# A change to a kernel

A Trainium2 kernel in raw Bass. Each change is traced through the code before it is run; then its result is given, and at the end why.

## The inputs

From the reference program:

~~~python
kernel_name = 'mk_xattn_seq_d1_seqx_r2_07db13'
_drawn_inputs = setup_inputs
def setup_inputs(seed: int=0):
    np.random.seed(seed)
    _w = jnp.asarray
    def _rec_inputs():
        import jax
        import jax.numpy as jnp
        _rk = jax.random.key(seed)
        x = -7.109e-05 + 0.9999 * jax.random.normal(jax.random.fold_in(_rk, 1), (8, 224, 512), jnp.float32)
        _lenS = 224 - jax.random.randint(jax.random.fold_in(_rk, 7), (8,), 0, max(1, 224 // 4) + 1, jnp.int32)
        _lenS2 = 750 - jax.random.randint(jax.random.fold_in(_rk, 8), (8,), 0, max(1, 750 // 4) + 1, jnp.int32)
        _ctx_1024P = jax.random.normal(jax.random.fold_in(_rk, 11), (8, 16, 512), jnp.float32)
        _ctx_1024c = jax.random.dirichlet(jax.random.fold_in(_rk, 511), 0.3 * jnp.ones((16,), jnp.float32), (8, 750))
        _ctx_1024t = jnp.einsum('bsk,bkd->bsd', _ctx_1024c, _ctx_1024P)
        _ctx_1024t = _ctx_1024t * jax.lax.rsqrt(jnp.mean(jnp.square(_ctx_1024t)) + 1e-12) * 0.953939
        ctx_1024 = -5.72187e-05 + 0.999849 * (_ctx_1024t + 0.3 * jax.random.normal(jax.random.fold_in(_rk, 611), (8, 750, 512), jnp.float32))
        return (x, ctx_1024)
    x, ctx_1024 = _rec_inputs()
    def _L0_xattn_setup():
        import jax, jax.numpy as jnp
        import numpy as np
        TOPK = 10
        NUM_HEADS = 16
        key = jax.random.key(seed)
        ks = jax.random.split(key, 8)
        B, N, S, D = (32, 1024, 1024, 512)
        sc = 1.0 / np.sqrt(D)
        return {'base_hidden': jax.random.normal(ks[0], (B, N, D), jnp.float32), 'scaffold_hidden': jax.random.normal(ks[1], (B, S, D), jnp.float32), 'in_proj_w': jax.random.normal(ks[2], (3 * D, D), jnp.float32) * sc, 'in_proj_b': jax.random.normal(ks[3], (3 * D,), jnp.float32) * 0.02, 'out_w': jax.random.normal(ks[4], (D, D), jnp.float32) * sc, 'out_b': jax.random.normal(ks[5], (D,), jnp.float32) * 0.02, 'score_w': jax.random.normal(ks[6], (1, D), jnp.float32) * sc, 'score_b': jax.random.normal(ks[7], (1,), jnp.float32) * 0.02}
    _L0_xattn_all = _L0_xattn_setup()
    _L0_xattn_in = {k: v for k, v in _L0_xattn_all.items() if k in ('in_proj_w', 'in_proj_b', 'out_w', 'out_b', 'score_w', 'score_b')}
    del _L0_xattn_all
    return {'x': x, 'ctx_1024': ctx_1024, 'L0_xattn_in_proj_w': _L0_xattn_in['in_proj_w'], 'L0_xattn_in_proj_b': _L0_xattn_in['in_proj_b'], 'L0_xattn_out_w': _L0_xattn_in['out_w'], 'L0_xattn_out_b': _L0_xattn_in['out_b'], 'L0_xattn_score_w': _L0_xattn_in['score_w'], 'L0_xattn_score_b': _L0_xattn_in['score_b']}
def setup_inputs(seed=0):
    import zlib
    import numpy as np
    out = dict(_drawn_inputs(seed))
    spreads = {}
    factors = {'L0_xattn_in_proj_b': 8.0, 'L0_xattn_out_b': 8.0}
    for name, (base, spread) in spreads.items():
        noise = np.random.default_rng([zlib.crc32(name.encode()), seed]).standard_normal(out[name].shape)
        drawn = base * np.exp(spread * noise) if base else spread * noise
        out[name] = jnp.asarray(drawn.astype(out[name].dtype))
    for name, factor in factors.items():
        out[name] = (out[name] * factor).astype(out[name].dtype)
    return out
~~~

## The kernel

This version passes the check below. Parts that the changes do not touch are left out, as marked.

~~~python
from contextlib import ExitStack
import concourse.bass as bass
from concourse import mybir
F32 = mybir.dt.float32
I32 = mybir.dt.int32
U32 = mybir.dt.uint32
ALU = mybir.AluOpType
ACT = mybir.ActivationFunctionType
AX = mybir.AxisListType
B, N, D, S = 8, 224, 512, 750
HEADS, TOPK = 16, 10
DH = D // HEADS
P = 128
DT = D // P
HPT = P // DH
S_T = 6
S_P = S // S_T
BANK_T = S_T // 2
X_P = N // 2
HQ = HEADS * TOPK
GROUPS = [(0, 2), (2, B)]
GB = max(b1 - b0 for b0, b1 in GROUPS)
BQ = B * TOPK
SCALE = float(DH) ** -0.5
LOWEST = -3.4028234663852886e38
QK_STEPS = DT
HC = HPT * TOPK
QUAD = 32
# ... lines 29 to 35 stand in the diff
    x_rows = x.rearrange("b n d -> (b n) d")
    out_rows = out.rearrange("b n d -> (b n) d")
    x_pairs = x.rearrange("b (p j) d -> p b j d", j=2)
    out_pairs = out.rearrange("b (p j) d -> p b j d", j=2)
    stack = ExitStack()
    with stack:
        def sb(name, shape, dt=F32):
            return stack.enter_context(nc.sbuf_tensor(name, shape, dt))
        def ps(name, shape):
            return stack.enter_context(nc.psum_tensor(name, shape, F32))
        def sem(name):
            return stack.enter_context(nc.semaphore(name))
        x_sb = sb("x_sb", [X_P, B, 2, D])
        wq_sb = sb("wq_sb", [P, DT, D])
        wk_sb = sb("wk_sb", [P, DT, D])
        wv_sb = sb("wv_sb", [P, DT, D])
        wo_sb = sb("wo_sb", [P, DT, D])
# ... lines 53 to 59 stand in the diff
        ones = sb("ones", [P, P])
# ... lines 61 to 86 stand in the diff
        heads = sb("heads", [P, DT, BQ])
        mix = sb("mix", [P, DT, HEADS, BQ])
        o_T = sb("o_T", [P, DT, BQ])
        y_sb = sb("y_sb", [BQ, D])
        logits_ps = [ps(f"logits_ps{n}", [P, 2, 512]) for n in range(2)]
        mix_ps = [ps(f"mix_ps{n}", [P, 512]) for n in range(2)]
        misc_ps = [ps(f"misc_ps{n}", [P, 512]) for n in range(2)]
# ... lines 94 to 115 stand in the diff
        mix_ready = [sem(f"mix_ready{n}") for n in range(2)]
# ... lines 117 to 126 stand in the diff
            def load_cols(b, n):
                sp.dma_start(ctx_c[n][:, :, :, :], ctx_cols[b, :, :, :, :]).then_inc(ctx_c_in[n], 16)
            def load_rows(b, n):
# ... lines 130 to 133 left out
            def load_x(b0, b1):
                for b in range(b0, b1):
                    sp.dma_start(x_sb[:, b, :, :], x_pairs[:, b, :, :]).then_inc(x_in[b], 16)
            def copy_x(b):
                sp.dma_start(out_pairs[:, b, :, :], x_sb[:, b, :, :]).then_inc(x_copied, 16)
# ... lines 139 to 150 stand in the diff
            sp.wait_ge(logits_done, 1)
            load_cols(2, 0)
            sp.wait_ge(logits_done, 2)
            load_cols(3, 1)
            sp.wait_ge(mix_ready[1], 1)
            load_rows(2, 0)
            sp.wait_ge(mix_ready[1], 2)
            load_rows(3, 1)
            sp.dma_start(wv_sb[:, :, :], wv).then_inc(wv_in, 16)
            sp.dma_start(wo_sb[:, :, :], wo).then_inc(wo_in, 16)
# ... lines 161 to 172 left out
            sp.wait_ge(scattered, 16)
        @block.gpsimd
        def _(pool):
            pool.memset(ident[:, :], 0.0).then_inc(consts_cleared, 1)
            pool.memset(own_batch[:, :, :], 0.0).then_inc(consts_cleared, 1)
            pool.memset(idx_diag[:, :, :], 0.0).then_inc(consts_done, 1)
            pool.wait_ge(consts_cleared, 2)
            pool.affine_select(out=ident[:, :], in_=ident[:, :], compare_op=ALU.not_equal, fill=1.0,
                               base=0, pattern=[[-1, P]], channel_multiplier=1).then_inc(consts_done, 1)
            pool.affine_select(out=own_batch[:, :, :], in_=own_batch[:, :, :], compare_op=ALU.not_equal, fill=1.0,
# ... lines 183 to 209 stand in the diff
                for step in range(QK_STEPS):
                    act.wait_ge(pair_done, step + 1)
                    nc.scalar.activation(
# ... lines 213 to 227 stand in the diff
                    part = probs[n][:, k * BANK_T:(k + 1) * BANK_T, :]
                    nc.scalar.activation(part, part, ACT.Exp, scale=SCALE).then_inc(exp_done, 1)
            def copy_mix(b, half):
                act.wait_ge(mix_ready[half], b + 1)
# ... lines 232 to 247 stand in the diff
                copy_mix(b - 1, 0)
                exponential(b, b % 2)
                copy_mix(b - 1, 1)
# ... lines 251 to 253 left out
        def _(dve):
            def score(b):
                dve.wait_ge(x_in[b], 16)
                for j in range(2):
                    if b:
                        dve.wait_ge(scored, 2 * b + j - 1)
                    nc.vector.tensor_tensor_reduce(
                        out=products[j][:, :], in0=x_sb[:, b, j, :], in1=score_w_sb[:, :], scale=1.0, scalar=0.0,
                        op0=ALU.mult, op1=ALU.add, accum_out=scores[:, j, b:b + 1]).then_inc(scored, 1)
            def link(ins, step):
# ... lines 264 to 278 stand in the diff
                nb = b1 - b0
                dve.wait_ge(topk_step, 6 * g + 4)
                link(nc.vector.max(top[0:nb, 8:16], score_rest[0:nb, :]), 6 * g + 5)
                link(nc.vector.max_index(top_idx[0:nb, 8:16], top[0:nb, 8:16], score_rest[0:nb, :]), 6 * g + 6)
                nc.vector.scalar_tensor_tensor(
                    out=idx_diag[0:nb, g, b0 * TOPK:b1 * TOPK].rearrange("p (b q) -> p b q", q=TOPK),
# ... lines 285 to 307 stand in the diff
                    dve.wait_ge(pair_done, step + 1)
                    nc.vector.tensor_copy(
                        qk[:, b0:b1, step, :].rearrange("p b (e r c) -> p r e b c", e=DT, r=2)[:, 1],
                        pair_ps[step % 2][1][:, 0:HQ // 2 * (b1 - b0)].rearrange("p (e b c) -> p e b c", e=DT, b=b1 - b0))\
                        .then_inc(high_copied, 1)
# ... lines 313 to 323 stand in the diff
                dve.wait_ge(logits_done, b + 1)
# ... lines 325 to 353 stand in the diff
                    dve.wait_ge(mix_ready[1], b - 1)
# ... lines 355 to 361 stand in the diff
                    .then_inc(sum_done, 1)
            def invert():
                dve.wait_ge(den_done, 1)
                nc.vector.reciprocal(inv_sum[:, :, :].rearrange("p e q -> p (e q)"), misc_ps[0][:, 0:DT * BQ]).then_inc(inv_done, 1)
# ... lines 366 to 374 left out
            def finish_output():
                dve.wait_ge(out_b_in, 16)
                for half in range(2):
                    cols = slice(half * (D // 2), (half + 1) * (D // 2))
# ... lines 379 to 414 stand in the diff
            copy_pairs()
            copy_key_dot(1)
            for b in range(2, B):
# ... lines 418 to 422 left out
            finish_heads()
            finish_output()
        @block.tensor
# ... lines 426 to 485 stand in the diff
                pe.wait_ge(shifted, 2 * GROUPS[0][1])
                for step in range(QK_STEPS):
                    if step >= 2:
                        pe.wait_ge(low_copied, step - 1)
                        pe.wait_ge(high_copied, step - 1)
                    elif step == 1:
                        pe.wait_ge(mix_out[0], GROUPS[0][1])
                        pe.wait_ge(mix_out[1], GROUPS[0][1])
                    for e in range(DT):
                        for r in range(2):
                            rows = slice(r * P // 2, (r + 1) * P // 2)
                            last = nc.tensor.matmul(pair_ps[step % 2][r][:, e * w:(e + 1) * w],
                                                    wk_sb[rows, e, step * P:(step + 1) * P],
                                                    q_diag[1][rows, e, :, 2 * r:2 * r + 2, :],
                                                    start=True, stop=True)
                    last.then_inc(pair_done, 1)
            def dot_key_bias(g):
# ... lines 503 to 511 stand in the diff
                pe.wait_ge(sum_done, B)
                for h in range(HPT):
                    last = nc.tensor.matmul(misc_ps[0][h * DH:(h + 1) * DH, 0:DT * BQ], ones[0:S_P, 0:DH],
# ... lines 515 to 520 stand in the diff
                    pe.wait_ge(shifted, 2 * b - 2)
                for t in range(S_T):
                    for f in range(DT):
                        if t * DT + f in between:
                            between[t * DT + f]()
                        last = nc.tensor.matmul(
                            logits_ps[n][0:S_P, t // BANK_T, (t % BANK_T) * HQ:(t % BANK_T + 1) * HQ],
                            ctx_c[n][:, f, t, :], qk[:, b, f, :], start=(f == 0), stop=(f == DT - 1))
                last.then_inc(logits_done, 1)
            def weigh(b, n, between):
                pe.wait_ge(ctx_r_in[n], (b // 2) * 64 + 64)
                pe.wait_ge(exp_done, 2 * b + 2)
# ... lines 533 to 540 stand in the diff
                            at = (2 * half + f) * S_T + t
                            if at in between:
                                between[at]()
                            last = nc.tensor.matmul(mix_ps[half][:, f * HQ:(f + 1) * HQ], ctx_r[n][:, t, c:c + P],
                                                    probs[n][:, t, :], start=(t == 0), stop=(t == S_T - 1))
                    last.then_inc(mix_ready[half], 1)
            def project_values():
                pe.wait_ge(wv_in, 16)
                pe.wait_ge(shifted, 2 * B)
                for half in range(2):
                    pe.wait_ge(mix_out[half], B)
                    for e in range(DT):
                        if e == DT - 1:
                            pe.wait_ge(inv_done, 1)
                        for t in range(2 * half, 2 * half + 2):
                            for h in range(HPT):
                                c = e * P + h * DH
                                last = nc.tensor.matmul(heads_ps[e][h * DH:(h + 1) * DH, 0:BQ], wv_sb[:, t, c:c + DH],
                                                        mix[:, t, e * HPT + h, :],
                                                        start=(t == 0), stop=(t == DT - 1), skip_group_check=True)
                        if half:
                            last.then_inc(o_ps, 1)
            def project_output():
                for half in range(2):
                    cols = slice(half * (D // 2), (half + 1) * (D // 2))
                    for e in range(DT):
                        if half == 0:
                            pe.wait_ge(o_done, e + 1)
# ... lines 569 to 593 stand in the diff
            pe.wait_ge(high_copied, QK_STEPS)
            logits(2, 0, {})
            logits(3, 1, {})
# ... lines 597 to 635 left out
~~~

## The check

Each version is built for the chip and then run in the instruction-level simulator with its race detector on. The run must end, and the outputs must be finite and agree with the reference within bounds. A version can fail by a data race, a semaphore race, a deadlock, NaN or inf, wrong values, a read of memory that it has not written, or a refusal by the build. The simulator fills memory that was never written with NaN and refuses most reads of bytes that still belong to an earlier tile.

## Change 1, to the kernel above

~~~diff
--- before.py
+++ after.py
@@ -29,7 +29,10 @@
 CB = HQ // QUAD
 QUADS = P // QUAD
 QK_UNITS = 2 * QK_STEPS
-WARM_SCORES, WARM_CHOICE, WARM_GATHER = 11, 14, 18
+WARM_SCORES, WARM_CHOICE, WARM_N = 9, 5, 256
+FIRST = GROUPS[0][1]
+PART = 32
+TILE = 64
 CTX_MAIN = 120
 EARLY_COPIES = 5
 def build(nc, x, ctx_rows, ctx_cols, wq, wk, wv, wo, in_bias, out_b, score_w, score_b, out):
@@ -53,7 +56,8 @@
         bias_sb = sb("bias_sb", [P, 3, DT])
         out_b_sb = sb("out_b_sb", [BQ, D])
         score_w_sb = sb("score_w_sb", [X_P, D])
-        score_b_sb = sb("score_b_sb", [GB, 1])
+        score_row = sb("score_row", [1, D])
+        score_b_sb = sb("score_b_sb", [X_P, 1])
         ctx_c = [sb(f"ctx_c{n}", [P, DT, S_T, S_P]) for n in range(2)]
         ctx_r = [sb(f"ctx_r{n}", [S_P, S_T, D]) for n in range(2)]
         ident = sb("ident", [P, P])
@@ -61,26 +65,35 @@
         own_batch = sb("own_batch", [GB, GB, TOPK])
         row_base_i = sb("row_base_i", [GB, len(GROUPS)], I32)
         row_base = sb("row_base", [GB, len(GROUPS)])
+        row_name_i = sb("row_name_i", [X_P, FIRST, 2], I32)
+        row_name = sb("row_name", [X_P, FIRST, 2])
+        one_hot = sb("one_hot", [X_P, FIRST, 2, PART])
+        regroup = sb("regroup", [P, FIRST, TOPK])
+        parts = sb("parts", [P, D])
+        head_mask = sb("head_mask", [P, HPT])
         products = [sb(f"product{j}", [X_P, D]) for j in range(2)]
         scores = sb("scores", [X_P, 2, B])
-        score_rows = sb("score_rows", [GB, N])
+        biased_scores = sb("biased_scores", [X_P, 2, B])
         score_rest = sb("score_rest", [GB, N])
         top = sb("top", [GB, 16])
         top_idx = sb("top_idx", [GB, 16], U32)
         idx_diag = sb("idx_diag", [GB, len(GROUPS), BQ])
-        row_idx = [sb(f"row_idx{g}", [b1 * TOPK, 1], U32) for g, (b0, b1) in enumerate(GROUPS)]
-        picked = [sb(f"picked{g}", [b1 * TOPK, D]) for g, (b0, b1) in enumerate(GROUPS)]
+        row_idx = sb("row_idx", [BQ, 1], U32)
+        picked = sb("picked", [BQ, D])
         picked_T = [sb(f"picked_T{g}", [P, DT, b1 * TOPK]) for g, (b0, b1) in enumerate(GROUPS)]
         q_diag = [sb(f"q_diag{g}", [P, DT, b1 - b0, HPT, TOPK])
                   for g, (b0, b1) in enumerate(GROUPS)]
+        q_sb = [sb(f"q_sb{g}", [P, DT, b1 - b0, TOPK]) for g, (b0, b1) in enumerate(GROUPS)]
         qk = sb("qk", [P, B, QK_STEPS, HQ])
-        key_rep = sb("key_rep", [P, DT, S_P])
-        key_dot = sb("key_dot", [P, B, HQ])
+        key_rep = sb("key_rep", [P, DT, QUAD])
+        key_rows = sb("key_rows", [QUAD, B, DT, HC])
+        key_dot = sb("key_dot", [QUAD, B, CB])
         col_max = sb("col_max", [P, HQ])
         quad_max = sb("quad_max", [P, QUADS, CB])
-        all_max = sb("all_max", [P, CB])
-        max_rows = sb("max_rows", [P, HQ])
-        shift = sb("shift", [S_P, HQ])
+        all_max = sb("all_max", [QUAD, CB])
+        biased_max = sb("biased_max", [QUAD, CB])
+        head_shift = sb("head_shift", [P, CB])
+        shift = sb("shift", [P, HQ])
         probs = [sb(f"probs{n}", [S_P, S_T, HQ]) for n in range(2)]
         prob_sum = sb("prob_sum", [S_P, B, HQ])
         inv_sum = sb("inv_sum", [P, DT, BQ])
@@ -94,22 +107,33 @@
         heads_ps = [misc_ps[1][:, :], logits_ps[1][:, 0, :], logits_ps[1][:, 1, :], misc_ps[0][:, :]]
         fold_ps = mix_ps + misc_ps
         pair_ps = [[logits_ps[1][:, 0, :], logits_ps[1][:, 1, :]], mix_ps]
-        key_ps = [[misc_ps[0], misc_ps[1]], [misc_ps[0], misc_ps[1]]]
+        key_ps = [logits_ps[1][:, 0, :], misc_ps[0][:, :]]
+        score_w_ps = mix_ps[0]
+        scores_ps = [misc_ps[1][0:FIRST, 0:N], misc_ps[1][0:GB, 0:N]]
+        idx_ps = misc_ps[1][0:X_P, N:N + FIRST * TOPK]
+        parts_ps = [logits_ps[0][:, k, 0:D // 2] for k in range(2)]
+        row_idx_ps = logits_ps[0][0:BQ, 1, 0:1]
+        picked_ps = [misc_ps[1], logits_ps[0][:, 0, :]]
+        query_ps = [[logits_ps[1][:, 0, :], logits_ps[1][:, 1, :]], [logits_ps[0][:, 1, :], logits_ps[0][:, 0, :]]]
         x_in = [sem(f"x_in{b}") for b in range(B)]
         score_w_in, score_b_in, bias_in, out_b_in = sem("score_w_in"), sem("score_b_in"), sem("bias_in"), sem("out_b_in")
         wq_in, wk_in, wv_in, wo_in = sem("wq_in"), sem("wk_in"), sem("wv_in"), sem("wo_in")
         ctx_c_in = [sem(f"ctx_c_in{n}") for n in range(2)]
         ctx_r_in = [sem(f"ctx_r_in{n}") for n in range(2)]
         consts_cleared, consts_done, vec_consts = sem("consts_cleared"), sem("consts_done"), sem("vec_consts")
+        regroup_done, mask_done = sem("regroup_done"), sem("mask_done")
+        score_w_ps_done, score_w_done = sem("score_w_ps_done"), sem("score_w_done")
         scored, scores_T, topk_step = sem("scored"), sem("scores_T"), sem("topk_step")
         idx_diag_done, idx_moved, idx_ready = sem("idx_diag_done"), sem("idx_moved"), sem("idx_ready")
-        gathered = [sem(f"gathered{g}") for g in range(len(GROUPS))]
+        idx_spread, hot_done, parts_ps_done, parts_done = sem("idx_spread"), sem("hot_done"), sem("parts_ps_done"), sem("parts_done")
+        gathered = sem("gathered")
         picked_T_ps, picked_T_done = sem("picked_T_ps"), sem("picked_T_done")
-        q_ps, q_done = sem("q_ps"), sem("q_done")
+        q_ps, q_biased, q_done = sem("q_ps"), sem("q_biased"), sem("q_done")
         qk_ps, qk_done = sem("qk_ps"), sem("qk_done")
         pair_done, low_copied, high_copied = sem("pair_done"), sem("low_copied"), sem("high_copied")
-        logits_done, max_step, rows_done, shift_done = sem("logits_done"), sem("max_step"), sem("rows_done"), sem("shift_done")
-        key_rep_done, key_dot_ps, key_dot_done = sem("key_rep_done"), sem("key_dot_ps"), sem("key_dot_done")
+        logits_done, max_step, shift_spread, shift_done = sem("logits_done"), sem("max_step"), sem("shift_spread"), sem("shift_done")
+        key_rep_done, key_rows_done = sem("key_rep_done"), sem("key_rows_done")
+        key_dot_ps, key_dot_done = sem("key_dot_ps"), sem("key_dot_done")
         heads_scaled = sem("heads_scaled")
         shifted, exp_done, sum_done, den_done = sem("shifted"), sem("exp_done"), sem("sum_done"), sem("den_done")
         inv_done = sem("inv_done")
@@ -117,10 +141,6 @@
         mix_out = [sem(f"mix_out{n}") for n in range(2)]
         o_ps, o_done, y_ps, y_done = sem("o_ps"), sem("o_done"), sem("y_ps"), sem("y_done")
         x_copied, scattered = sem("x_copied"), sem("scattered")
-        def scores_from(g):
-            return misc_ps[1][0:GROUPS[0][1], 0:N] if g == 0 else mix_ps[1][0:GROUPS[1][1] - GROUPS[1][0], 0:N]
-        def idx_from(g):
-            return misc_ps[1][0:GROUPS[0][1] * TOPK, N:N + 1] if g == 0 else logits_ps[0][0:BQ, 1, 0:1]
         block = stack.enter_context(nc.Block())
         @block.sync
         def _(sp):
@@ -139,12 +159,11 @@
             load_x(*GROUPS[0])
             sp.dma_start(wq_sb[:, :, :], wq).then_inc(wq_in, 16)
             sp.dma_start(wk_sb[:, :, :], wk).then_inc(wk_in, 16)
-            load_x(GROUPS[1][0], GROUPS[1][0] + 2)
-            sp.wait_ge(gathered[0], 16)
             load_cols(0, 0)
+            load_x(2, 6)
             load_cols(1, 1)
-            load_x(GROUPS[1][0] + 2, B)
             load_rows(0, 0)
+            load_x(6, B)
             load_rows(1, 1)
             for b in range(B):
                 sp.wait_ge(x_in[b], 16)
@@ -183,27 +202,41 @@
                                base=0, pattern=[[-1, GB], [0, TOPK]], channel_multiplier=1).then_inc(consts_done, 1)
             pool.iota(row_base_i[:, :], pattern=[[GROUPS[1][0] * N, len(GROUPS)]], base=0, channel_multiplier=N)\
                 .then_inc(consts_done, 1)
-            def gather(g):
-                pool.wait_ge(idx_ready, g + 1)
-                pool.indirect_dma_start(out=picked[g][:, :], out_offset=None, in_=x_rows,
-                                        in_offset=bass.IndirectOffsetOnAxis(ap=row_idx[g][:, 0:1], axis=0))\
-                    .then_inc(gathered[g], 16)
-            gather(0)
-            gather(1)
+            pool.iota(row_name_i[:, :, :], pattern=[[N, FIRST], [1, 2]], base=0, channel_multiplier=2)\
+                .then_inc(consts_done, 1)
+            pool.memset(one_hot[:, :, :, :], 0.0).then_inc(consts_done, 1)
+            pool.memset(regroup[:, :, :], 0.0).then_inc(regroup_done, 1)
+            pool.memset(head_mask[:, :], 0.0).then_inc(mask_done, 1)
+            for i in range(2 * FIRST):
+                pool.wait_ge(regroup_done, i + 1)
+                pool.affine_select(out=regroup[:, i // 2, :], in_=regroup[:, i // 2, :], compare_op=ALU.not_equal, fill=1.0,
+                                   base=-PART * i, pattern=[[-1, TOPK]], channel_multiplier=1).then_inc(regroup_done, 1)
+            pool.wait_ge(regroup_done, 2 * FIRST + 1)
+            pool.wait_ge(mask_done, 1)
+            for h in range(HPT):
+                pool.memset(head_mask[h * DH:(h + 1) * DH, h:h + 1], 1.0).then_inc(mask_done, 1)
+            pool.wait_ge(idx_ready, 1)
+            pool.indirect_dma_start(out=picked[:, :], out_offset=None, in_=x_rows,
+                                    in_offset=bass.IndirectOffsetOnAxis(ap=row_idx[:, 0:1], axis=0)).then_inc(gathered, 16)
             pool.wait_ge(x_copied, 16 * B)
             pool.wait_ge(y_done, 2)
-            pool.indirect_dma_start(out=out_rows, out_offset=bass.IndirectOffsetOnAxis(ap=row_idx[1][:, 0:1], axis=0),
+            pool.indirect_dma_start(out=out_rows, out_offset=bass.IndirectOffsetOnAxis(ap=row_idx[:, 0:1], axis=0),
                                     in_=y_sb[:, :], in_offset=None).then_inc(scattered, 16)
         @block.scalar
         def _(act):
-            act.dma_start(score_w_sb[:, :], score_w.broadcast_to([X_P, D])).then_inc(score_w_in, 16)
-            act.dma_start(score_b_sb[:, :], score_b.broadcast_to([GB, 1])).then_inc(score_b_in, 16)
+            act.dma_start(score_row[:, :], score_w).then_inc(score_w_in, 16)
+            act.dma_start(score_b_sb[:, :], score_b.broadcast_to([X_P, 1])).then_inc(score_b_in, 16)
             act.dma_start(bias_sb[:, :, :], in_bias).then_inc(bias_in, 16)
+            def copy_score_w():
+                act.wait_ge(score_w_ps_done, 1)
+                nc.scalar.activation(score_w_sb[:, :], score_w_ps[0:X_P, :], ACT.Copy).then_inc(score_w_done, 1)
+            def copy_parts():
+                act.wait_ge(parts_ps_done, 1)
+                nc.scalar.activation(parts[:, 0:D // 2], parts_ps[0], ACT.Copy).then_inc(parts_done, 1)
             def copy_queries(g):
                 b0, b1 = GROUPS[g]
-                picked_ps = misc_ps[1] if g == 0 else logits_ps[0][:, 0, :]
                 act.wait_ge(picked_T_ps, g + 1)
-                nc.scalar.activation(picked_T[g][:, :, :], picked_ps[:, 0:DT * b1 * TOPK]
+                nc.scalar.activation(picked_T[g][:, :, :], picked_ps[g][:, 0:DT * b1 * TOPK]
                                      .rearrange("p (t q) -> p t q", t=DT), ACT.Copy).then_inc(picked_T_done, 1)
             def copy_pairs():
                 b0, b1 = GROUPS[1]
@@ -213,15 +246,12 @@
                         qk[:, b0:b1, step, :].rearrange("p b (e r c) -> p r e b c", e=DT, r=2)[:, 0],
                         pair_ps[step % 2][0][:, 0:HQ // 2 * (b1 - b0)].rearrange("p (e b c) -> p e b c", e=DT, b=b1 - b0),
                         ACT.Copy).then_inc(low_copied, 1)
-            def copy_fold(g):
-                b0, b1 = GROUPS[g]
-                for u in range(QK_UNITS):
-                    half, step = u // QK_STEPS, u % QK_STEPS
-                    act.wait_ge(qk_ps, u + 1)
-                    nc.scalar.activation(
-                        qk[:, b0:b1, step, half * (HQ // 2):(half + 1) * (HQ // 2)].rearrange("p b (e c) -> p e b c", e=2),
-                        fold_ps[u % 4][:, 0:HQ // 2 * (b1 - b0)].rearrange("p (e b c) -> p e b c", e=2, b=b1 - b0),
-                        ACT.Copy).then_inc(qk_done, 1)
+            def copy_fold():
+                for step in range(QK_STEPS):
+                    act.wait_ge(qk_ps, step + 1)
+                    nc.scalar.activation(qk[:, 0:FIRST, step, :].rearrange("p b (e c) -> p e b c", e=DT),
+                                         fold_ps[step][:, 0:HQ * FIRST].rearrange("p (e b c) -> p e b c", e=DT, b=FIRST),
+                                         ACT.Copy).then_inc(qk_done, 1)
             def exponential(b, n):
                 for k in range(2):
                     act.wait_ge(shifted, 2 * b + k + 1)
@@ -232,16 +262,18 @@
                 nc.scalar.activation(mix[:, 2 * half:2 * half + 2, :, b * TOPK:(b + 1) * TOPK],
                                      mix_ps[half][:, 0:2 * HQ].rearrange("p (t h q) -> p t h q", t=2, h=HEADS),
                                      ACT.Copy).then_inc(mix_out[half], 1)
+            copy_score_w()
+            copy_parts()
             copy_queries(0)
-            copy_fold(0)
+            copy_fold()
             act.dma_start(out_b_sb[:, :], out_b.broadcast_to([BQ, D])).then_inc(out_b_in, 16)
             exponential(0, 0)
             copy_mix(0, 0)
             exponential(1, 1)
             copy_mix(0, 1)
             copy_mix(1, 0)
+            copy_mix(1, 1)
             copy_queries(1)
-            copy_mix(1, 1)
             copy_pairs()
             exponential(2, 0)
             for b in range(3, B):
@@ -264,15 +296,16 @@
                 ins.then_inc(topk_step, 1)
                 dve.wait_ge(topk_step, step)
             def choose_eight(g):
-                nb = GROUPS[g][1] - GROUPS[g][0]
+                b0, b1 = GROUPS[g]
+                nb = b1 - b0
+                score_rows = scores_ps[g]
+                dve.wait_ge(scored, 2 * b1)
+                nc.vector.tensor_scalar(biased_scores[:, :, b0:b1], scores[:, :, b0:b1], score_b_sb[:, 0:1], None, ALU.add)\
+                    .then_inc(topk_step, 1)
                 dve.wait_ge(scores_T, g + 1)
-                link(nc.vector.tensor_scalar(
-                    score_rows[0:nb, :].rearrange("b (p j) -> b j p", j=2),
-                    scores_from(g).rearrange("b (j p) -> b j p", j=2), score_b_sb[0:nb, 0:1], None, ALU.add),
-                    6 * g + 1)
-                link(nc.vector.max(top[0:nb, 0:8], score_rows[0:nb, :]), 6 * g + 2)
-                nc.vector.max_index(top_idx[0:nb, 0:8], top[0:nb, 0:8], score_rows[0:nb, :]).then_inc(topk_step, 1)
-                nc.vector.match_replace(score_rest[0:nb, :], top[0:nb, 0:8], score_rows[0:nb, :], LOWEST)\
+                link(nc.vector.max(top[0:nb, 0:8], score_rows), 6 * g + 2)
+                nc.vector.max_index(top_idx[0:nb, 0:8], top[0:nb, 0:8], score_rows).then_inc(topk_step, 1)
+                nc.vector.match_replace(score_rest[0:nb, :], top[0:nb, 0:8], score_rows, LOWEST)\
                     .then_inc(topk_step, 1)
             def choose_rest(g):
                 b0, b1 = GROUPS[g]
@@ -285,23 +318,33 @@
                     in0=top_idx[0:nb, 0:TOPK].unsqueeze(1).broadcast_to([nb, nb, TOPK]),
                     scalar=row_base[0:nb, g:g + 1], in1=own_batch[0:nb, 0:nb, :], op0=ALU.add, op1=ALU.mult)\
                     .then_inc(idx_diag_done, 1)
-            def move_idx(g):
-                dve.wait_ge(idx_moved, g + 1)
-                nc.vector.tensor_copy(row_idx[g][:, :], idx_from(g)).then_inc(idx_ready, 1)
+            def mark_rows():
+                dve.wait_ge(idx_spread, 1)
+                nc.vector.tensor_tensor(
+                    one_hot[:, :, :, 0:TOPK],
+                    idx_ps.rearrange("p (b q) -> p b q", b=FIRST).unsqueeze(2).broadcast_to([X_P, FIRST, 2, TOPK]),
+                    row_name[:, :, :].unsqueeze(3).broadcast_to([X_P, FIRST, 2, TOPK]), ALU.is_equal).then_inc(hot_done, 1)
+            def copy_parts():
+                dve.wait_ge(parts_ps_done, 2)
+                nc.vector.tensor_copy(parts[:, D // 2:D], parts_ps[1]).then_inc(parts_done, 1)
+            def move_idx():
+                dve.wait_ge(idx_moved, 1)
+                nc.vector.tensor_copy(row_idx[:, :], row_idx_ps).then_inc(idx_ready, 1)
             def spread_queries(g):
                 b0, b1 = GROUPS[g]
                 nb = b1 - b0
                 for half in range(2):
-                    q_from = misc_ps[half] if g == 0 else logits_ps[0][:, 1 - half, :]
+                    es = slice(2 * half, 2 * half + 2)
                     dve.wait_ge(q_ps, 2 * g + half + 1)
-                    for h in range(HPT):
-                        rows = slice(h * DH, (h + 1) * DH)
-                        last = nc.vector.tensor_tensor(
-                            q_diag[g][rows, 2 * half:2 * half + 2, :, h, :],
-                            q_from[rows, 0:2 * nb * TOPK].rearrange("p (t b q) -> p t b q", t=2, b=nb),
-                            bias_sb[rows, 0, 2 * half:2 * half + 2].unsqueeze(2).unsqueeze(3)
-                            .broadcast_to([DH, 2, nb, TOPK]), ALU.add)
-                    last.then_inc(q_done, 1)
+                    nc.vector.tensor_tensor(
+                        q_sb[g][:, es, :, :], query_ps[g][half][:, 0:2 * nb * TOPK].rearrange("p (t b q) -> p t b q", t=2, b=nb),
+                        bias_sb[:, 0, es].unsqueeze(2).unsqueeze(3).broadcast_to([P, 2, nb, TOPK]), ALU.add).then_inc(q_biased, 1)
+                    dve.wait_ge(q_biased, 2 * g + half + 1)
+                    nc.vector.tensor_tensor(
+                        q_diag[g][:, es, :, :, :].rearrange("p t b h q -> p (t b) h q"),
+                        q_sb[g][:, es, :, :].rearrange("p t b q -> p (t b) q").unsqueeze(2).broadcast_to([P, 2 * nb, HPT, TOPK]),
+                        head_mask[:, :].unsqueeze(1).unsqueeze(3).broadcast_to([P, 2 * nb, HPT, TOPK]), ALU.mult)\
+                        .then_inc(q_done, 1)
             def copy_pairs():
                 b0, b1 = GROUPS[1]
                 for step in range(QK_STEPS):
@@ -313,11 +356,16 @@
             def copy_key_dot(g):
                 b0, b1 = GROUPS[g]
                 dve.wait_ge(key_dot_ps, g + 1)
-                for k in range(2):
+                for e in range(DT):
                     nc.vector.tensor_copy(
-                        key_dot[0:S_P, b0:b1, 2 * k * HC:2 * (k + 1) * HC].rearrange("p b (e c) -> p e b c", e=2),
-                        key_ps[g][k][0:S_P, 0:2 * HC * (b1 - b0)].rearrange("p (e b c) -> p e b c", e=2, b=b1 - b0))\
-                        .then_inc(key_dot_done, 1)
+                        key_rows[:, b0:b1, e, :],
+                        key_ps[g][e * QUAD:(e + 1) * QUAD, 0:HC * (b1 - b0)].rearrange("p (b c) -> p b c", b=b1 - b0))\
+                        .then_inc(key_rows_done, 1)
+                dve.wait_ge(key_rows_done, DT * (g + 1))
+                nc.vector.tensor_reduce(
+                    key_dot[:, b0:b1, :].rearrange("p b k -> p (b k)"),
+                    key_rows[:, b0:b1, :, :].rearrange("p b e c -> p (b e c)").rearrange("p (k c) -> p k c", c=QUAD),
+                    AX.X, ALU.max, apply_transpose=True).then_inc(key_dot_done, 1)
             def tiles(n):
                 return logits_ps[n][0:S_P, :, 0:BANK_T * HQ].rearrange("p k (t c) -> p k t c", t=BANK_T)
             def find_max(b, n):
@@ -325,29 +373,28 @@
                 nc.vector.tensor_reduce(col_max[0:S_P, :], tiles(n).rearrange("p k t c -> p c k t"), AX.XY, ALU.max)\
                     .then_inc(max_step, 1)
             def find_shift(b):
-                at = 10 * b
-                dve.wait_ge(key_dot_done, 2 if b < GROUPS[0][1] else 4)
+                at = 8 * b
                 dve.wait_ge(max_step, at + 1)
-                nc.vector.tensor_tensor(col_max[0:S_P, :], col_max[0:S_P, :], key_dot[0:S_P, b, :], ALU.add)\
-                    .then_inc(max_step, 1)
-                dve.wait_ge(max_step, at + 2)
                 nc.vector.tensor_reduce(quad_max[:, 0, :], col_max[:, :].rearrange("p (k c) -> p k c", c=QUAD), AX.X, ALU.max,
                                         apply_transpose=True).then_inc(max_step, 1)
-                dve.wait_ge(max_step, at + 3)
+                dve.wait_ge(max_step, at + 2)
                 for q in range(1, QUADS):
                     nc.vector.tensor_copy(quad_max[0:QUAD, q, :], quad_max[q * QUAD:(q + 1) * QUAD, 0, :]).then_inc(max_step, 1)
+                dve.wait_ge(max_step, at + 5)
+                nc.vector.tensor_reduce(all_max[:, :], quad_max[0:QUAD, :, :].rearrange("p q k -> p k q"), AX.X, ALU.max)\
+                    .then_inc(max_step, 1)
+                dve.wait_ge(key_dot_done, 1 if b < GROUPS[0][1] else 2)
                 dve.wait_ge(max_step, at + 6)
-                nc.vector.tensor_reduce(all_max[0:QUAD, :], quad_max[0:QUAD, :, :].rearrange("p q k -> p k q"), AX.X, ALU.max)\
+                nc.vector.tensor_tensor(biased_max[:, :], all_max[:, :], key_dot[:, b, :], ALU.add).then_inc(max_step, 1)
+                dve.wait_ge(max_step, at + 7)
+                nc.vector.tensor_tensor(head_shift[0:QUAD, :], key_dot[:, b, :], biased_max[:, :], ALU.subtract)\
                     .then_inc(max_step, 1)
-                dve.wait_ge(max_step, at + 7)
+                dve.wait_ge(max_step, at + 8)
                 for q in range(1, QUADS):
-                    nc.vector.tensor_copy(all_max[q * QUAD:(q + 1) * QUAD, :], all_max[0:QUAD, :]).then_inc(max_step, 1)
-                dve.wait_ge(max_step, at + 10)
-                nc.vector.transpose(max_rows[:, :].rearrange("p (k c) -> p k c", c=QUAD),
-                                    all_max[:, :].unsqueeze(2).broadcast_to([P, CB, QUAD])).then_inc(rows_done, 1)
-                dve.wait_ge(rows_done, b + 1)
-                nc.vector.tensor_tensor(shift[:, :], key_dot[0:S_P, b, :], max_rows[0:S_P, :], ALU.subtract)\
-                    .then_inc(shift_done, 1)
+                    nc.vector.tensor_copy(head_shift[q * QUAD:(q + 1) * QUAD, :], head_shift[0:QUAD, :]).then_inc(shift_spread, 1)
+                dve.wait_ge(shift_spread, 3 * b + 3)
+                nc.vector.transpose(shift[:, :].rearrange("p (k c) -> p k c", c=QUAD),
+                                    head_shift[:, :].unsqueeze(2).broadcast_to([P, CB, QUAD])).then_inc(shift_done, 1)
             def subtract_max(b, n):
                 dve.wait_ge(shift_done, b + 1)
                 if b >= 2:
@@ -355,7 +402,7 @@
                 for k in range(2):
                     nc.vector.tensor_tensor(
                         probs[n][:, k * BANK_T:(k + 1) * BANK_T, :], tiles(n)[:, k, :, :],
-                        shift[:, :].unsqueeze(1).broadcast_to([S_P, BANK_T, HQ]), ALU.add).then_inc(shifted, 1)
+                        shift[0:S_P, :].unsqueeze(1).broadcast_to([S_P, BANK_T, HQ]), ALU.add).then_inc(shifted, 1)
             def sum_probs(b, n):
                 dve.wait_ge(exp_done, 2 * b + 2)
                 nc.vector.tensor_reduce(prob_sum[:, b, :], probs[n][:, :, :].rearrange("p t c -> p c t"), AX.X, ALU.add)\
@@ -379,36 +426,39 @@
                     dve.wait_ge(y_ps, half + 1)
                     nc.vector.tensor_tensor(y_sb[:, cols], logits_ps[0][0:BQ, half, 0:D // 2], out_b_sb[:, cols],
                                             ALU.add).then_inc(y_done, 1)
-            for g in range(len(GROUPS)):
-                nc.vector.memset(q_diag[g][:, :, :, :, :], 0.0).then_inc(vec_consts, 1)
             nc.vector.memset(ones[:, :], 1.0).then_inc(vec_consts, 1)
-            dve.wait_ge(consts_done, 4)
+            nc.vector.memset(col_max[:, :], LOWEST).then_inc(vec_consts, 1)
+            dve.wait_ge(consts_done, 6)
             nc.vector.tensor_copy(row_base[:, :], row_base_i[:, :]).then_inc(vec_consts, 1)
-            nc.vector.memset(col_max[:, :], LOWEST).then_inc(vec_consts, 1)
-            dve.wait_ge(vec_consts, 5)
-            dve.wait_ge(score_w_in, 16)
+            nc.vector.tensor_copy(row_name[:, :, :], row_name_i[:, :, :]).then_inc(vec_consts, 1)
+            dve.wait_ge(bias_in, 16)
+            nc.vector.tensor_copy(key_rep[:, :, :], bias_sb[:, 1, :].unsqueeze(2).broadcast_to([P, DT, QUAD]))\
+                .then_inc(key_rep_done, 1)
+            dve.wait_ge(vec_consts, 4)
+            dve.wait_ge(score_w_done, 1)
+            dve.wait_ge(score_b_in, 16)
             score(0)
             score(1)
-            dve.wait_ge(score_b_in, 16)
             choose_eight(0)
             choose_rest(0)
-            move_idx(0)
-            dve.wait_ge(bias_in, 16)
-            nc.vector.tensor_copy(key_rep[:, :, :], bias_sb[:, 1, :].unsqueeze(2).broadcast_to([P, DT, S_P]))\
-                .then_inc(key_rep_done, 1)
+            mark_rows()
+            copy_parts()
+            dve.wait_ge(mask_done, 1 + HPT)
             spread_queries(0)
             copy_key_dot(0)
-            for b in range(GROUPS[1][0], B):
+            for b in range(2, 6):
                 score(b)
             find_max(0, 0)
             find_shift(0)
             subtract_max(0, 0)
+            score(6)
+            find_max(1, 1)
+            find_shift(1)
+            subtract_max(1, 1)
+            score(7)
             choose_eight(1)
             choose_rest(1)
-            find_max(1, 1)
-            move_idx(1)
-            find_shift(1)
-            subtract_max(1, 1)
+            move_idx()
             sum_probs(0, 0)
             sum_probs(1, 1)
             spread_queries(1)
@@ -426,60 +476,85 @@
         def _(pe):
             def keep_warm(n):
                 for _ in range(n):
-                    nc.tensor.matmul(logits_ps[1][:, 1, 0:P], ones[:, :], ones[:, :], start=True, stop=True)
+                    nc.tensor.matmul(logits_ps[1][:, 1, 0:WARM_N], ones[:, :], ones[:, 0:1].broadcast_to([P, WARM_N]),
+                                     start=True, stop=True)
+            def spread_score_w():
+                pe.wait_ge(score_w_in, 16)
+                nc.tensor.matmul(score_w_ps[0:X_P, :], ones[0:1, 0:X_P], score_row[:, :], start=True, stop=True)\
+                    .then_inc(score_w_ps_done, 1)
             def transpose_scores(g):
                 b0, b1 = GROUPS[g]
-                pe.wait_ge(scored, 2 * b1)
+                pe.wait_ge(topk_step, 6 * g + 1)
                 for j in range(2):
-                    last = nc.tensor.transpose(scores_from(g)[:, j * X_P:(j + 1) * X_P],
-                                               scores[:, j, b0:b1], ident[0:X_P, 0:X_P])
+                    last = nc.tensor.transpose(scores_ps[g].rearrange("b (p j) -> b j p", j=2)[:, j],
+                                               biased_scores[:, j, b0:b1], ident[0:X_P, 0:X_P])
                 last.then_inc(scores_T, 1)
-            def move_idx(g):
-                pe.wait_ge(idx_diag_done, g + 1)
-                if g:
-                    pe.wait_ge(shifted, 2)
-                for k in range(g + 1):
-                    b0, b1 = GROUPS[k]
-                    last = nc.tensor.matmul(idx_from(g), idx_diag[0:b1 - b0, k, 0:GROUPS[g][1] * TOPK],
-                                            ones[0:b1 - b0, 0:1], start=(k == 0), stop=(k == g))
+            def spread_idx():
+                pe.wait_ge(idx_diag_done, 1)
+                nc.tensor.matmul(idx_ps, ones[0:FIRST, 0:X_P], idx_diag[0:FIRST, 0, 0:FIRST * TOPK], start=True, stop=True)\
+                    .then_inc(idx_spread, 1)
+            def pick_rows():
+                pe.wait_ge(hot_done, 1)
+                for half in range(2):
+                    for b in range(FIRST):
+                        for j in range(2):
+                            at = (2 * b + j) * PART
+                            last = nc.tensor.matmul(parts_ps[half][at:at + PART, :], one_hot[:, b, j, :],
+                                                    x_sb[:, b, j, half * (D // 2):(half + 1) * (D // 2)],
+                                                    start=True, stop=True)
+                    last.then_inc(parts_ps_done, 1)
+            def join_rows():
+                pe.wait_ge(regroup_done, 2 * FIRST + 1)
+                pe.wait_ge(parts_done, 2)
+                for t in range(DT):
+                    for j in range(P // TILE):
+                        last = nc.tensor.matmul(picked_ps[0][j * TILE:(j + 1) * TILE, t * FIRST * TOPK:(t + 1) * FIRST * TOPK],
+                                                parts[:, t * P + j * TILE:t * P + (j + 1) * TILE],
+                                                regroup[:, :, :].rearrange("p b q -> p (b q)"), start=True, stop=True)
+                last.then_inc(picked_T_ps, 1)
+            def move_idx():
+                pe.wait_ge(idx_diag_done, 2)
+                pe.wait_ge(shifted, 2)
+                for k, (b0, b1) in enumerate(GROUPS):
+                    last = nc.tensor.matmul(row_idx_ps, idx_diag[0:b1 - b0, k, :], ones[0:b1 - b0, 0:1],
+                                            start=(k == 0), stop=(k == 1))
                 last.then_inc(idx_moved, 1)
-            def transpose_picked(g):
-                nq = GROUPS[g][1] * TOPK
-                picked_ps = misc_ps[1] if g == 0 else logits_ps[0][:, 0, :]
-                pe.wait_ge(gathered[g], 16)
+            def transpose_picked():
+                pe.wait_ge(gathered, 16)
                 for t in range(DT):
-                    last = nc.tensor.transpose(picked_ps[:, t * nq:(t + 1) * nq], picked[g][:, t * P:(t + 1) * P],
-                                               ident[0:nq, 0:nq])
+                    last = nc.tensor.transpose(picked_ps[1][:, t * BQ:(t + 1) * BQ], picked[:, t * P:(t + 1) * P],
+                                               ident[0:BQ, 0:BQ])
                 last.then_inc(picked_T_ps, 1)
             def project_queries(g):
                 b0, b1 = GROUPS[g]
                 nq = (b1 - b0) * TOPK
                 if g:
-                    pe.wait_ge(idx_ready, 2)
+                    pe.wait_ge(idx_ready, 1)
                 pe.wait_ge(picked_T_done, g + 1)
                 for half in range(2):
-                    q_to = misc_ps[half] if g == 0 else logits_ps[0][:, 1 - half, :]
                     for k in range(2):
                         e = 2 * half + k
                         for t in range(DT):
-                            last = nc.tensor.matmul(q_to[:, k * nq:(k + 1) * nq], wq_sb[:, t, e * P:(e + 1) * P],
-                                                    picked_T[g][:, t, b0 * TOPK:b1 * TOPK], start=(t == 0), stop=(t == DT - 1))
+                            for j in range(P // TILE):
+                                c = e * P + j * TILE
+                                last = nc.tensor.matmul(query_ps[g][half][j * TILE:(j + 1) * TILE, k * nq:(k + 1) * nq],
+                                                        wq_sb[:, t, c:c + TILE], picked_T[g][:, t, b0 * TOPK:b1 * TOPK],
+                                                        start=(t == 0), stop=(t == DT - 1), skip_group_check=True)
                     last.then_inc(q_ps, 1)
             def fold_keys():
-                w = HPT * TOPK * GROUPS[0][1]
-                pe.wait_ge(q_done, 1)
-                for u in range(QK_UNITS):
-                    half, step = u // QK_STEPS, u % QK_STEPS
-                    if u >= 4:
-                        pe.wait_ge(qk_done, u - 3)
-                    if u == 3:
-                        pe.wait_ge(q_done, 2)
-                    for k in range(2):
-                        e = 2 * half + k
-                        last = nc.tensor.matmul(fold_ps[u % 4][:, k * w:(k + 1) * w], wk_sb[:, e, step * P:(step + 1) * P],
-                                                q_diag[0][:, e, :, :, :].rearrange("p b h q -> p (b h q)"),
-                                                start=True, stop=True)
-                    last.then_inc(qk_ps, 1)
+                w = HC * FIRST
+                for half in range(2):
+                    pe.wait_ge(q_done, half + 1)
+                    for step in range(QK_STEPS):
+                        for e in range(2 * half, 2 * half + 2):
+                            for j in range(P // TILE):
+                                c = step * P + j * TILE
+                                last = nc.tensor.matmul(fold_ps[step][j * TILE:(j + 1) * TILE, e * w:(e + 1) * w],
+                                                        wk_sb[:, e, c:c + TILE],
+                                                        q_diag[0][:, e, :, :, :].rearrange("p b h q -> p (b h q)"),
+                                                        start=True, stop=True)
+                        if half:
+                            last.then_inc(qk_ps, 1)
             def fold_pairs():
                 w = HPT // 2 * TOPK * (GROUPS[1][1] - GROUPS[1][0])
                 pe.wait_ge(q_done, 4)
@@ -503,9 +578,8 @@
                 w = HC * (GROUPS[g][1] - GROUPS[g][0])
                 pe.wait_ge(key_rep_done, 1)
                 pe.wait_ge(q_done, 2 * g + 2)
-                pe.wait_ge(qk_done, QK_UNITS)
                 for e in range(DT):
-                    last = nc.tensor.matmul(key_ps[g][e // 2][0:S_P, (e % 2) * w:(e % 2 + 1) * w], key_rep[:, e, :],
+                    last = nc.tensor.matmul(key_ps[g][e * QUAD:(e + 1) * QUAD, 0:w], key_rep[:, e, :],
                                             q_diag[g][:, e, :, :, :].rearrange("p b h q -> p (b h q)"), start=True, stop=True)
                 last.then_inc(key_dot_ps, 1)
             def sum_rows():
@@ -515,6 +589,16 @@
                                             prob_sum[:, :, :].rearrange("p b (e h q) -> p h e b q", e=DT, h=HPT)[:, h],
                                             start=True, stop=True)
                 last.then_inc(den_done, 1)
+            def first_logits():
+                pe.wait_ge(ctx_c_in[0], 16)
+                for f in range(DT):
+                    pe.wait_ge(qk_done, f + 1)
+                    for t in range(S_T):
+                        last = nc.tensor.matmul(
+                            logits_ps[0][0:S_P, t // BANK_T, (t % BANK_T) * HQ:(t % BANK_T + 1) * HQ],
+                            ctx_c[0][:, f, t, :], qk[:, 0, f, :], start=(f == 0 and t % BANK_T == 0), stop=(f == DT - 1),
+                            skip_group_check=True)
+                last.then_inc(logits_done, 1)
             def logits(b, n, between):
                 pe.wait_ge(ctx_c_in[n], (b // 2) * 16 + 16)
                 if b >= 2:
@@ -533,8 +617,6 @@
                 for half in range(2):
                     if b:
                         pe.wait_ge(mix_out[half], b)
-                    elif half:
-                        pe.wait_ge(topk_step, 7)
                     for f in range(2):
                         for t in range(S_T):
                             c = (2 * half + f) * P
@@ -569,25 +651,28 @@
                         last = nc.tensor.matmul(logits_ps[0][0:BQ, half, 0:D // 2], o_T[:, e, :], wo_sb[:, e, cols],
                                                 start=(e == 0), stop=(e == DT - 1))
                     last.then_inc(y_ps, 1)
-            pe.wait_ge(consts_done, 4)
-            pe.wait_ge(vec_consts, 3)
+            pe.wait_ge(vec_consts, 1)
+            spread_score_w()
             keep_warm(WARM_SCORES)
+            pe.wait_ge(consts_done, 6)
             transpose_scores(0)
             keep_warm(WARM_CHOICE)
-            move_idx(0)
-            keep_warm(WARM_GATHER)
-            transpose_picked(0)
-            keep_warm(2)
+            spread_idx()
+            pick_rows()
+            keep_warm(1)
+            join_rows()
             pe.wait_ge(wq_in, 16)
             project_queries(0)
             pe.wait_ge(wk_in, 16)
             fold_keys()
             dot_key_bias(0)
-            pe.wait_ge(qk_done, QK_UNITS)
-            logits(0, 0, {})
-            logits(1, 1, {2: lambda: transpose_scores(1)})
-            weigh(0, 0, {4: lambda: move_idx(1)})
-            weigh(1, 1, {12: lambda: transpose_picked(1), 18: lambda: project_queries(1)})
+            first_logits()
+            pe.wait_ge(key_rows_done, DT)
+            logits(1, 1, {})
+            weigh(0, 0, {})
+            weigh(1, 1, {1: lambda: transpose_scores(1), 12: move_idx})
+            transpose_picked()
+            project_queries(1)
             fold_pairs()
             dot_key_bias(1)
             pe.wait_ge(low_copied, QK_STEPS)
~~~

### Trace

1. Diff in order.
- Constants: warm-up counts change; `FIRST`=2, `PART`=32, `TILE`=64.
- SBUF: adds `score_row`, `row_name*`, `one_hot`, `regroup`, `parts`, `head_mask`, `biased_scores`, `q_sb`, `key_rows`, `biased_max`, `head_shift`. Drops `score_rows`, `max_rows` and one `picked`/`row_idx`. Reshapes `key_rep`, `key_dot`, `all_max`, `shift`.
- PSUM aliases: `key_ps`, `score_w_ps`, `scores_ps`, `idx_ps`, `parts_ps`, `row_idx_ps`, `picked_ps`, `query_ps`. New semaphores.
- SP: context loads no longer wait for a gather. Pool: new constants, one gather.
- ACT: copies of the score weight and parts, four-step `copy_fold`, `copy_mix(1, 1)` earlier.
- DVE: bias before the transpose, one-hot rows, masked queries, small `key_dot`, new shift chain, new order.
- PE: `spread_score_w`, `spread_idx`, `pick_rows`, `join_rows`, 64-column tiles, `first_logits`, moved callbacks.

2. Space. The large buffers are x 32768, weights 32768, contexts 24000+24576, `qk` 20480, `mix` 20480. With all the rest the total is about 207076 bytes, against about 212,800 usable. The margin is near 5.6 KiB, and the net growth is only about 1 KiB. PSUM stays at 4+2+2 = 8 banks.

3. Pool constants. `consts_done` counts idx_diag 1, ident 2, own_batch 3, row_base 4, row_name 5, one_hot 6; DVE and PE both wait for 6. `regroup_done` is 1 after the memset; i=0 waits 1, i=1 waits 2, i=3 waits 4 and leaves 5, and PE waits 5. The Trainium skill's GPSIMD page says consecutive Pool instructions are no barrier between cores; each of these dependent steps has its wait. `mask_done` 1 precedes the four column memsets, and DVE waits for 5.

4. Score weight. `ones` is DVE's first constant, so `pe.wait_ge(vec_consts, 1)` covers it, DVE being in order. K=1, M=112, N=512 fills `mix_ps[0]`; ACT copies it after `score_w_ps_done`, and DVE waits `score_w_done`. Both `ones[0:1]` and `score_row` have writers and waits.

5. Top-k counts. The bias add gives `topk_step` 6g+1, `max` 6g+2, `max_index` and `match_replace` 6g+4, the rest 6g+6. The transpose waits 1 or 7, consistent. Is the column order right? The output view `(p j) -> j p` puts partition p, half j at column 2p+j, which is the row number. DVE reads these scores directly from PSUM, one PSUM tensor per instruction.

6. Can `spread_idx` hit `misc_ps[1]` while DVE still reads scores? `idx_diag_done` follows DVE's wait for `topk_step` 4, so those readers have finished. The product has 20 columns at 224:244. Each column sums one live batch and one zero: `idx_diag` holds zero or the masked product. `row_name` is 224b+j+2p, the same numbering, exact in fp32.

7. One-hot selection. The compare writes q 0..9 of each 32, and the memset left 10..31 zero. First trip b=0,j=0 writes partitions 0:32; middle b=1,j=0 writes 64:96; last b=1,j=1 writes 96:128. All 128 rows of both halves are thus written. ACT reads bank 0 while PE writes bank 1 of `logits_ps[0]`; DVE reads bank 1 after `parts_ps_done` 2. No bank is shared at that time.

8. `join_rows`: regroup has ones at 32·(2b+j)+q for column (b,q), so it sums the two parities. The output is [64,20] at columns 20t, matching `picked_T[0]`. The index reader in `misc_ps[1]` finished at `hot_done`.

9. Queries. In bank `logits_ps[1][half]`, the order k, t, j opens two groups at once: j=0 in quadrants 0-1, j=1 in 2-3. Does one start clear the other's bits? The PSUM page limits clearing to the written quadrants, so no. k=1 starts after k=0 is complete. DVE waits `q_ps`, then `q_biased` 2g+half+1, then multiplies by the mask. Every element of `q_diag` is written, so the missing memset leaves no hole. The patterns have three free dimensions, as (t b) merges.

10. `fold_keys`. Half 0 writes e=0,1 in all four banks, half 1 adds columns 160:320, and only then `qk_ps` rises. No ACT read starts on a bank before that. Each product is a single matmul, so cleared bits do not matter. The earlier ACT readers of `mix_ps[0]` and `misc_ps[1]` are ordered through `score_w_done`/`scored` and `picked_T_done`. `copy_fold` reads 320 columns as (e b c), the order written.

11. Key dot. `key_ps[0]` reuses the query bank after `q_done` 2, hence after DVE's read. Four 32-row outputs are copied to partitions 0:32, `key_rows_done` reaches 4, and then the transposed max yields `key_dot[c,b,k]` for column 32k+c. 160·nb divides by 32. PE waits `key_rows_done` 4 before `logits(1, 1)` overwrites the bank. For g=1, w=240 fits `misc_ps[0]`, and the count becomes 8.

12. Shift. `max_step` per batch: 1 max, 2 transposed reduce, 5 copies, 6 all_max, 7 biased, 8 head_shift; the next base is 8b. `shift_spread` gives 3b+3. The value is key_dot − (max+key_dot), the former value, since all key-dot rows are equal. `col_max` rows 125..127 stay `LOWEST`. The transpose fills 128 rows and 125 are read.

13. `first_logits` interleaves open groups in a bank. f=0,t=0 starts and clears the bank; t=1,2 have no start, find clear bits and overwrite; t=3 starts bank 1. f=1..3 accumulate on set bits. Old parts data has its bits cleared too. `parts_done` 2 orders the earlier readers. f waits `qk_done` f+1, ending at 4.

14. Deadlock around group 1. PE in `weigh(1, 1)` at 1 waits `topk_step` 7. DVE reaches it after `subtract_max(1, 1)` and `score(7)`, which need only logits and inputs. At 12, `move_idx` waits `idx_diag_done` 2, whose scores came from at 1. `mix_out[1]` ≥1 at half 1 needs ACT's `exponential(1, 1)` and `copy_mix(0, 1)`, both available. ACT's `copy_mix(1, 1)` needs only the end of `weigh(1, 1)`, before `picked_T_ps` 2. DVE then moves the index, Pool gathers, PE transposes. No cycle.

15. Banks there. `row_idx_ps` in `logits_ps[0]` bank 1 comes after `shifted` 2. `query_ps[1][0]` overwrites it after `idx_ready` 1, and bank 0 after `picked_T_done` 2. The removed wait for `topk_step` 7 guarded scores in `mix_ps[1]`, which now live in `misc_ps[1]`; that bank's fold reader ended at `qk_done` 4. `fold_pairs` keeps its waits. Omitted tails of DVE, PE and SP cannot be checked.

16. Weighing: no printed line shows a fault. The riskiest access is the unstarted accumulation in `first_logits`; it is closed by `start=(f == 0 and t % BANK_T == 0)` with f outermost. The forecast is a pass, with residual doubt about builder rules for the small tiles.

Verdict before the run: it passes the check (chance of passing: 86 in 100).

### Result

The version passed the check. It also gave the right result on a Trainium2 chip.

## Why change 1 passed

A near version failed with a data race:

~~~text
RaceCondition: Serialization hazard (Pool instruction with Q7 core 2 writing SBUF partitions 32-47 then Pool instruction with Q7 core 0 writing SBUF partitions 32-47): the earlier instruction is Pool instruction #19 and engine Pool is only synchronized with Pool instructions through #18 when the current instruction issues; two Q7 cores both reading, or both writing, the same 16 SBUF partitions at the same time can corrupt data and hang the Pool engine (seen on trn2 hardware). Make the Pool engine wait for the earlier instruction's completion before it issues the current one.
Earlier instruction:
[cut]
~~~

From that version to this one (the hunks that bear on the fault; 6 others are left out):

~~~diff
--- before.py
+++ after.py
@@ -212,4 +212,5 @@
                 pool.affine_select(out=regroup[:, i // 2, :], in_=regroup[:, i // 2, :], compare_op=ALU.not_equal, fill=1.0,
                                    base=-PART * i, pattern=[[-1, TOPK]], channel_multiplier=1).then_inc(regroup_done, 1)
+            pool.wait_ge(regroup_done, 2 * FIRST + 1)
             pool.wait_ge(mask_done, 1)
             for h in range(HPT):
~~~

The easiest place to break is Pool's constant code. The last `affine_select` on `regroup` starts at partition 0, so core 2 writes partitions 32-47. The memset of `head_mask[h * DH:(h + 1) * DH, h:h + 1]` with h=1 starts at partition 32, so its core 0 writes those same partitions.

The buffers differ and no data depends on the order. Yet the message states the rule: two cores must not both write the same 16 partitions at once, and Pool must wait for the earlier instruction. The GPSIMD page says consecutive Pool instructions are no barrier between cores.

The near version had only `pool.wait_ge(mask_done, 1)`, which covers the mask memset. The loop's own waits reach `regroup_done` 4, which leaves the i=3 select open. That select is likely #19, matching "only synchronized ... through #18"; the printed part of the message names cores and partitions, not buffers.

Here `pool.wait_ge(regroup_done, 2 * FIRST + 1)` waits for 5: one memset plus four selects. The four mask memsets that follow cover disjoint 32-partition ranges, so they need no wait among themselves.

The trace in hindsight. The forecast was right. The pass rests mainly on steps 3, 13 and 14, but step 3 closed Pool on data dependence alone: it gave the value 5 only to PE ("PE waits 5") and never named Pool's own wait for it. It did not ask which core serves partition 32 when an operand starts there, so the real risk went untested. The recounted space total, 207076 bytes, and the semaphore counts agree with the code. The result settles step 16's doubt about builder rules for the small tiles, and shows that the omitted tails noted in step 15 hide no failure. The chip run also gave the right result.

To carry over. When a change adds Pool compute instructions whose operands start at different partitions, map cores from each start partition and check for a Pool wait between any two that put different cores on the same 16 partitions, even in unrelated buffers.
